# A change to a kernel

A Trainium2 kernel in raw Bass. Each change is traced through the code before it is run; then its result is given, and at the end why.

## The inputs

From the reference program:

~~~python
kernel_name = 'mk_adj_preln_d2_adj_r2_5f3689'
~~~

The reference program's inputs, by name, type and shape:

~~~text
x: float32 [4096, 128]
adj: float32 [4096, 4096]
L0_gnn_weight: float32 [128, 128]
L0_gnn_bias: float32 [128]
L1_gnn_context: float32 [4096, 256]
L1_gnn_W_common: float32 [128, 256]
L1_gnn_w_left: float32 [128]
L1_gnn_b_left: float32 []
L1_gnn_w_right: float32 [128]
L1_gnn_b_right: float32 []
~~~

## The kernel

This version passes the check below. Parts that the changes do not touch are left out, as marked.

~~~python
import math
from contextlib import ExitStack
import concourse.bass as bass
from concourse import mybir
F32 = mybir.dt.float32
F16 = mybir.dt.float16
BF16 = mybir.dt.bfloat16
I8 = mybir.dt.int8
I32 = mybir.dt.int32
F8 = mybir.dt.float8e4
ALU = mybir.AluOpType
ACT = mybir.ActivationFunctionType
AX_X = mybir.AxisListType.X
RMAX = bass.bass_isa.ReduceOp.max
P = 128
Q = 32
NQ = P // Q
L = 4
CH = L * P
XSLOTS = 4
W = L * NQ * 16
RH = L * NQ // 2
HB = 2
HALVES = L // HB
TSLOTS = 4
XT_AHEAD = 4
BESIDE = 8
BESIDE_FIRST = 8
HIGH_BY_ACT = 5
CLIPPED_BY_POOL = 2
LOW, HIGH = range(NQ // 2), range(NQ // 2, NQ)
MIN_NORM2 = 1e-30
MAX_NORM = 1.0 - 1e-5
ARTANH_RIM = 6.103033822758835
ARTANH_CLIP = 1.0 - 1e-7
LN_EPS = 1e-5
SLOPE = 0.2
SCALE = 4096.0
ONES = 2.0 ** -15 * (1.0 + 0x383838 / 2.0 ** 23)
EDGE_SCALE, EDGE_BIAS = -2.0 ** 60, 2.0 ** -80
class Steps:
    def __init__(self, eng, sem, base=0):
        self.eng, self.sem, self.base, self.n = eng, sem, base, 0
    def __call__(self, ins):
        self.n += 1
        ins.then_inc(self.sem, 1)
        self.eng.wait_ge(self.sem, self.base + self.n)
def bass_two_graph_layers(nc, x, adj, weight, bias, context, w_common, w_left, b_left, w_right, b_right, out):
    N, D = x.shape
    C = context.shape[1]
    NK = N // P
    NC = N // CH
    TH = NC * HALVES
    GW = 2 * D + 2
    assert D == P and NC % 2 == 0 and NC >= 4 and w_common.shape == (P, C)
    with ExitStack() as ctx:
        def sb(name, shape, dt):
            return ctx.enter_context(nc.sbuf_tensor(name, shape, dt))
        def sem(name):
            return ctx.enter_context(nc.semaphore(name))
        mask = sb("mask", [P, NC, NK, CH], I8)
        h2_room = sb("h2_room", [P, NK * D * 4], I8)
        XT_BYTES = NK * D * 4
        SLOTS = 4
        assert SLOTS * 2 * L * CH == XT_BYTES and NC == 2 * SLOTS
        phase_1_bytes = XT_BYTES + XSLOTS * CH * L * 4 + TSLOTS * CH * 4
        phase_2_bytes = SLOTS * 2 * L * CH + 2 * NK * GW * 2
        room = sb("room", [P, max(phase_1_bytes, phase_2_bytes) + CH * 4], I8)
        relu_u = sb("relu_u", [P, L, D], F32)
        xk = sb("xk", [P, L, D], F32)
        ident = sb("ident", [P, P], F32)
        r_col = sb("r_col", [P, NK], F32)
        factors = sb("factors", [P, 4, NK], F32)
        a_col, b_col, s1_col, s0_col = (factors[:, n, :] for n in range(4))
        post = sb("post", [P, 64], F32)
        stats = sb("stats", [P, L, 6], F32)
        mv = sb("mv", [P, L, 2], F32)
        powers = sb("powers", [P, 2 * L], F32)
        constants = sb("constants", [P, 5], F32)
        def view(tensor, offset, shape, dt):
            size = {F32: 4, F16: 2, I32: 4, I8: 1, F8: 1}[dt]
            n = 1
            for s in shape:
                n *= s
            v = tensor[:, offset:offset + n * size].bitcast(dt)
            if len(shape) == 2:
                v = v.rearrange("p (a b) -> p a b", a=shape[0])
            if len(shape) == 3:
                v = v.rearrange("p (a b c) -> p a b c", a=shape[0], b=shape[1])
            return v
# ... lines 91 to 102 left out
        G = [view(room, nl_at + w * (gw_bytes + CH * 4), [NK, GW], F16) for w in (0, 1)]
        assert 2 * RH * W * 4 <= gw_bytes and gw_bytes + CH * 4 <= 3 * RH * W * 4
        slot_bytes = 2 * L * CH
        def halves_of(dt, shape):
            n = L * CH
            return ([view(room, at * slot_bytes + half * n, shape, dt) for at in range(SLOTS)] for half in (0, 1))
# ... lines 109 to 113 left out
        h2 = view(h2_room, 0, [NK, D], F32)
        o = 0
        summed = view(h2_room, o, [L, GW], F32)
        o += L * GW * 4
        neg_part = view(h2_room, o, [2, GW], F32)
        o += 2 * GW * 4
        y = view(h2_room, o, [L, D], F32)
        o += L * D * 4
        x1k = view(h2_room, o, [L, D], F32)
        nl = [nl_even, relu_u[:].rearrange("p l d -> p (l d)")]
        scratch = mask[:, :, :, :].rearrange("p c k i -> p (c k i)")
        place = [NC * NK * CH]
        spare_loaded = [view(scratch, (NC - 1) * NK * CH + n * RH * W * 4, [RH, W], F32) for n in range(2)]
        loaded += spare_loaded
        tiles = (NC - 1) * NC
        slot_of = [t % len(loaded) for t in range(tiles)]
        slot_of += [n for n in slot_of[-len(loaded):] if n < XSLOTS] * 2
        before = [max([u for u in range(t) if slot_of[u] == n], default=None) for t, n in enumerate(slot_of)]
        behind = [min([u for u in range(t + 1, len(slot_of)) if slot_of[u] == n], default=None)
                  for t, n in enumerate(slot_of)]
        assert len(slot_of) == NC * NC and NK * CH == len(spare_loaded) * RH * W * 4
        def tmp(shape):
            n = 4
            for d in shape:
                n *= d
            place[0] -= n
            assert place[0] >= NK * CH
            return view(scratch, place[0], shape, F32)
        h = tmp([NK, D])
        cx = tmp([NK, C])
        w_wide, Wc = tmp([2, P]), tmp([C])
        x_in, mx = tmp([NK, D]), tmp([NK, D + 1])
        W_in, WT, b_colv, hb_colv = tmp([D]), tmp([D + 1]), tmp([1]), tmp([1])
        bias_b, hb, b_sq = tmp([D]), tmp([D]), tmp([D])
        hT = tmp([2, L * P])
        stats0, mv0 = tmp([NK, 6]), tmp([NK, 2])
        sv, table_cells = tmp([26, NK]), tmp([5])
        def products_in(t):
            return t.rearrange("p k d -> p (k d)")[:, 0:BESIDE * C].rearrange("p (k c) -> p k c", c=C)
        last_part = NK // BESIDE - 1
        first_products, products = products_in(x_in), products_in(cx[:, last_part * BESIDE:, :])
        spare_at = (NC - 2) * L * D * 4
        def late(shape):
            nonlocal spare_at
            at = spare_at
            spare_at += math.prod(shape) * 4
            assert spare_at <= NK * D * 4
            return view(h2_room, at, shape, F32)
        v_rows, lr, extreme, neg_l = late([2, C]), late([2, NK]), late([2]), late([NK])
        wlr, top_wide, neg_rows = late([4]), late([P]), late([NK])
        assert NK == Q
        ps = ctx.enter_context(nc.psum_tensor("ps", [P, 8, 512], F32))
        acc = [ps[:, 2 * n:2 * n + 2, 0:CH // 2] for n in (0, 1)]
        support, sq1, sq2 = (ps[:, n, :].rearrange("p (l d) -> p l d", l=L) for n in (5, 6, 7))
        ps_hT = [ps[:, 0, :], ps[:, 1, :]]
        ps_mx = [ps[:, n:n + 2, 0:2 * (D + 1)].rearrange("p n (a d) -> p n a d", a=2) for n in (2, 6)]
        fb = ps[:, 4:4 + XT_AHEAD, 0:D]
        ps_v, ps_W, ps_top = ps[:, 4, :], ps[:, 5, 0:P + 1], ps[:, 4, 0:P]
        nl_dram = nc.dram_tensor("neg_left", (NK, P), F32, kind="Internal").ap()
        weights_in, context_weights_in = sem("weights_in"), sem("context_weights_in")
        x_in_sem, cx_in = [sem(f"x_loaded_{s}") for s in range(NC)], [sem(f"context_loaded_{l}") for l in range(L)]
        zeroed, ident_made, powers_made = sem("ident_zeroed"), sem("ident_made"), sem("powers_made")
        adj_in = [sem(f"adj_loaded_{s}") for s in range(len(loaded))]
        block_turned, block_multiplied, half_signed = sem("block_turned"), sem("block_multiplied"), sem("half_signed")
        dve_step, pool_step, weight_heads, weights_summed = (sem("dve_step"), sem("pool_step"), sem("weight_heads"),
                                                            sem("weights_summed"))
        bias_summed, bias_powers, bias_tanh, bias_ready = (sem("bias_summed"), sem("bias_powers"), sem("bias_tanh"),
                                                           sem("bias_ready"))
        small_turned, wt_copied, w_widened = sem("small_turned"), sem("wt_copied"), sem("w_widened")
        spread0_ready, mean0_ready, h_ready = sem("spread0_ready"), sem("mean0_ready"), sem("h_ready")
        clipped, h_squared = sem("clipped"), sem("h_squared")
        hT_turned, hT_copied = sem("hT_turned"), sem("hT_copied")
        mx_done, mx_squared, mx_copied = sem("mx_done"), sem("mx_squared"), sem("mx_copied")
        roots_asked, roots_done = sem("roots_asked"), sem("roots_done")
        act_asked, act_done = sem("act_asked"), sem("act_done")
        tangent_scales, fb_ready, xt_ready = sem("tangent_scales"), sem("fb_ready"), sem("xt_ready")
        v_made, v_copied = sem("v_made"), sem("v_copied")
        beside_step, nl_stored, factors_ready = sem("beside_step"), sem("nl_stored"), sem("factors_ready")
        r_ready, top_ready = sem("r_ready"), sem("top_ready")
        neg_ready, neg_turned = sem("neg_ready"), sem("neg_turned")
        top_widened, top_spread = sem("top_widened"), sem("top_spread")
        exponents_ready, exponentials_done = sem("exponents_ready"), sem("exponentials_done")
        post_step = sem("post_step")
        support_copied, support_turned = sem("support_copied"), sem("support_turned")
        relu_ready, u_squared, relu_squared = sem("relu_ready"), sem("u_squared"), sem("relu_squared")
        sums_ready, norms_ready = sem("sums_ready"), sem("norms_ready")
        shrunk_ready, tanh_ready = sem("shrunk_ready"), sem("tanh_ready")
        xk_loaded, x1_ready, x1_stored = sem("xk_loaded"), sem("x1_ready"), sem("x1_stored")
        var_ready, norm2_ready, h2_ready = sem("var_ready"), sem("norm2_ready"), sem("h2_ready")
        nl_loaded = [sem("nl_loaded_even"), sem("nl_loaded_odd")]
        weight_cols = sem("weight_cols")
        head_ready, rest_ready, rest0_ready = sem("head_ready"), sem("rest_ready"), sem("rest0_ready")
        edges_ready, signs_ready, compared, coded = (sem("edges_ready"), sem("signs_ready"), sem("compared"),
                                                     sem("coded"))
        parts_ready, parts_used = sem("parts_ready"), sem("parts_used")
        rows_summed, neg_scaled, rows_taken = sem("rows_summed"), sem("neg_scaled"), sem("rows_taken")
        recip_ready, summed_read, final_step = sem("recip_ready"), sem("summed_read"), sem("final_step")
        y_relu, rest0_scaled, head0_ready = sem("y_relu"), sem("rest0_scaled"), sem("head0_ready")
        x1_loaded, y_ready, out_stored = sem("x1_loaded"), sem("y_ready"), sem("out_stored")
        def nodes(t):
            return t.rearrange("(l b s q) d -> s b q l d", b=NQ, l=L, q=Q)
        x_n, out_n = nodes(x), nodes(out)
        cx_l = context.rearrange("(l b s q) d -> l b q s d", b=NQ, l=L, q=Q)
        adj_n = adj.rearrange("(h r s q) (l b j) -> s l h b q r j", h=2, r=RH, q=Q, b=NQ, j=W)
        def load_tile(eng, c, tile, quarters):
            n = slot_of[c * NC + tile]
            for b in quarters:
                eng.dma_start(loaded[n][b * Q:(b + 1) * Q], adj_n[c, *run_and_half(c, tile), b]).then_inc(adj_in[n], 16)
        def run_and_half(c, tile):
            return (tile // 2, tile % 2) if isinstance(c, int) and c == 0 else (tile % L, tile // L)
        def blocks_of(c, unit):
            first = unit % L * 2 * L + run_and_half(c, unit // L)[0]
            return first, first + L
        tangent_order = [k for unit in range(NK) if unit // L % 2 == 0 for k in blocks_of(0, unit)]
        def pick(view_, c):
            if isinstance(c, int):
                return view_[c]
            v = view_[bass.ds(c, 1)]
            names = "abdefg"[:len(v.shape) - 1]
            return v.rearrange(f"z {' '.join(names)} -> (z {names[0]}) {' '.join(names[1:])}")
        def chunked(eng, chunk):
            chunk(0, 0)
            chunk(1, 1)
            with eng.Fori(1, NC // 2) as pair:
                chunk(pair * 2, 0)
                chunk(pair * 2 + 1, 1)
        def cols(t, start, n):
            return t[:, start:start + n] if isinstance(start, int) else t[:, bass.ds(start, n)]
        def nl_count(c, parity):
            if isinstance(c, int):
                return 16 * (c // 2 + 1)
            return c * 8 + (8 if parity else 16)
        def slot(c, g):
            return g % SLOTS
        def slot_free(eng, c, g):
            if g >= SLOTS:
                eng.wait_ge(parts_used, c * (NC - 1) + g - SLOTS + 1)
            elif not (isinstance(c, int) and c == 0):
                if g == SLOTS - 1:
                    eng.wait_ge(rows_summed, c * L)
                else:
                    eng.wait_ge(parts_used, c * (NC - 1) - (NC - 1) + g + SLOTS + 1)
        def compared_by_dve(c, g):
            if isinstance(c, int) and c == 0:
                return L if g == 0 else 1
            return HB
        def by_l(t, l, j=None):
            v = t.rearrange("p (s l) d -> p l s d", l=L)[:, l]
            return v if j is None else v[:, j * L:(j + 1) * L]
        def four(g):
            return slice(g * L, (g + 1) * L)
# ... lines 265 to 267 left out
            def load_x_in(g, blocks):
                for b in blocks:
                    sp.dma_start(x_in[b * Q:(b + 1) * Q, four(g)], x_n[g, b]).then_inc(x_in_sem[g], 16)
# ... lines 271 to 274 left out
            def load_context():
                for l in range(L):
                    for b in range(NQ):
                        sp.dma_start(by_l(cx, l)[b * Q:(b + 1) * Q], cx_l[l, b]).then_inc(cx_in[l], 16)
            def load(c):
                for g in range(NC):
                    if c == 0 and g == XSLOTS:
                        load_context()
                        sp.wait_ge(roots_asked, 1)
                    t = c * NC + g
                    if before[t] is not None:
                        sp.wait_ge(block_turned, L * (before[t] + 1))
                    load_tile(sp, c, g, LOW if t >= len(loaded) else (0, 2, 1, 3))
            def neg_left_row(c, parity):
                sp.dma_start(nl[parity], (nl_dram[c * L:(c + 1) * L] if isinstance(c, int) else
                                          nl_dram[bass.ds(c * L, L)]).rearrange("(a l) p -> a (l p)", a=1)
                             .broadcast_to([P, CH])).then_inc(nl_loaded[parity], 16)
# ... lines 292 to 296 left out
            def rows_out(p):
                os = pick(out_n, p)
                for b in range(NQ):
                    sp.dma_start(x1k[b * Q:(b + 1) * Q], os[b]).then_inc(x1_loaded, 16)
                sp.wait_ge(y_ready, p + 1)
                for b in range(NQ):
                    sp.dma_start(os[b], y[b * Q:(b + 1) * Q]).then_inc(out_stored, 16)
            def chunk_of_phase_2(c, parity):
                sp.wait_ge(parts_ready, c * NC - NC)
                neg_left_row(c, parity)
                rows_out(c - 2)
# ... lines 308 to 324 left out
        def _(pool):
# ... lines 326 to 340 left out
            def power(dst, src, exponent):
                n = src.shape[1]
                return nc.gpsimd.tensor_tensor(dst, src, exponent.broadcast_to([P, n]), ALU.pow)
            def square_h(g):
                pool.wait_ge(h_ready, g + 1)
                pool.wait_ge(clipped, g + 1)
                nc.gpsimd.tensor_tensor(x_in[:, four(g), :], h[:, four(g), :], h[:, four(g), :], ALU.mult).then_inc(
                    h_squared, 1)
# ... lines 349 to 363 left out
            def product_of(w, part):
                ks = slice(part * BESIDE, (part + 1) * BESIDE)
                room_of = first_products if part == last_part else products
                side(tt(room_of, cx[:, ks, :], v_rows[:, w, :].unsqueeze(1).broadcast_to([P, BESIDE, C]), ALU.mult))
            def sum_of(w, part):
                ks = slice(part * BESIDE, (part + 1) * BESIDE)
                room_of = first_products if part == last_part else products
                n = C // 2
                while n:
                    dst = room_of[:, :, 0:n] if n > 1 else lr[:, w, ks].unsqueeze(2)
                    side(tt(dst, room_of[:, :, 0:n], room_of[:, :, n:2 * n], ALU.add))
                    n //= 2
            def sums_and_rows():
                tt(r_col[:], lr[:, 1, :], wlr[:, 3:4].broadcast_to([P, NK]), ALU.add).then_inc(r_ready, 1)
                side(tt(lr[:, 0, :], lr[:, 0, :], wlr[:, 2:3].broadcast_to([P, NK]), ALU.add))
                tt(neg_l, constants[:, 2:3].broadcast_to([P, NK]), lr[:, 0, :], ALU.subtract).then_inc(neg_ready, 1)
            def store_rows():
                pool.wait_ge(neg_turned, 1)
                for b in range(NQ):
                    pool.dma_start(nl_dram[:, b * Q:(b + 1) * Q], neg_rows[b * Q:(b + 1) * Q]).then_inc(nl_stored, 16)
            def widen_largest():
                pool.wait_ge(top_ready, 1)
                nc.gpsimd.tensor_copy(top_wide, extreme[:, 0:1].broadcast_to([P, P])).then_inc(top_widened, 1)
            def exponents():
                pool.wait_ge(top_ready, 2)
                R = extreme[:, 1:2].broadcast_to([P, NK])
                side(tt(a_col, lr[:, 0, :], R, ALU.add))
                side(tt(s1_col, r_col[:], R, ALU.subtract))
                side(tt(b_col, a_col, constants[:, 0:1].broadcast_to([P, NK]), ALU.mult))
                side(tt(s0_col, s1_col, constants[:, 0:1].broadcast_to([P, NK]), ALU.mult))
                nc.gpsimd.tensor_scalar(lr[:, 0, :], a_col, 0.0, None, ALU.max)
                side(nc.gpsimd.tensor_scalar(neg_l, a_col, 0.0, SLOPE, ALU.min, ALU.mult))
                side(tt(lr[:, 0, :], lr[:, 0, :], neg_l, ALU.add))
                tt(a_col, a_col, lr[:, 0, :], ALU.subtract).then_inc(exponents_ready, 1)
                tt(b_col, b_col, lr[:, 0, :], ALU.subtract).then_inc(exponents_ready, 1)
            def scaled_weights():
                pool.wait_ge(exponentials_done, 1)
                two = factors[:, 2:4, :].rearrange("p a k -> p (a k)")
                tt(two, two, constants[:, 1:2].broadcast_to([P, 2 * NK]), ALU.mult).then_inc(factors_ready, 1)
            part_order = [last_part] + list(range(last_part))
            turns = [(w, part) for part in part_order for w in range(2)]
            def beside(n):
                w, part = turns[n // 2] if n < 2 * len(turns) else (None, None)
                if part is not None:
                    product_of(w, part) if n % 2 == 0 else sum_of(w, part)
                elif n == 2 * len(turns):
                    sums_and_rows()
                elif n == 2 * len(turns) + 1:
                    store_rows()
                elif n == 2 * len(turns) + 2:
                    widen_largest()
                elif n == 2 * len(turns) + 3:
                    exponents()
            def shrink(p):
                UI, RN, F, VN = (post[:, a:a + L] for a in (8, 12, 20, 24))
                pool.wait_ge(sums_ready, p + 1)
                chain = Steps(pool, post_step, p * POOL_POST)
                chain(nc.gpsimd.tensor_scalar(post[:, 0:8], post[:, 0:8], MIN_NORM2, None, ALU.max))
                chain(tt(post[:, 8:16], post[:, 0:8], powers[:], ALU.pow))
                chain(nc.gpsimd.tensor_scalar(F, UI, ARTANH_RIM, 1.0, ALU.mult, ALU.min))
                tt(VN, F, RN, ALU.mult).then_inc(shrunk_ready, 1)
                chain(tt(post[:, 16:20], post[:, 4:8], powers[:, 0:L], ALU.pow))
            def residual(p):
                INV, TH_, TF, CO = (post[:, a:a + L] for a in (16, 28, 32, 56))
                pool.wait_ge(tanh_ready, p + 1)
                chain = Steps(pool, post_step, p * POOL_POST + 4)
                chain(nc.gpsimd.tensor_scalar(TF, TH_, MAX_NORM, None, ALU.min))
                chain(tt(CO, TF, INV, ALU.mult))
                chain(tt(relu_u[:], relu_u[:], CO.unsqueeze(2).broadcast_to([P, L, D]), ALU.mult))
                pool.wait_ge(xk_loaded, p * (16 * NQ) + 16 * NQ)
                tt(xk[:], relu_u[:], xk[:], ALU.add).then_inc(x1_ready, 1)
            def affine(p):
                pool.wait_ge(var_ready, p + 1)
                chain = Steps(pool, post_step, p * POOL_POST + 7)
                nc.gpsimd.tensor_scalar(post[:, 44:48], mv[:, :, 0], -1.0, None, ALU.mult)
                chain(nc.gpsimd.tensor_scalar(post[:, 40:44], mv[:, :, 1], LN_EPS, None, ALU.add))
                chain(tt(post[:, 48:52], post[:, 40:44], powers[:, 0:L], ALU.pow))
                tt(post[:, 36:40], post[:, 44:48], post[:, 48:52], ALU.mult).then_inc(norm2_ready, 1)
            POOL_POST = 9
            def store_x1(p):
                pool.wait_ge(x1_ready, p + 1)
                for b in range(NQ):
                    pool.dma_start(out_n[p, b], xk[b * Q:(b + 1) * Q]).then_inc(x1_stored, 16)
            def load_x(p):
                if p:
                    pool.wait_ge(x1_stored, p * (16 * NQ))
                    pool.wait_ge(h2_ready, p)
                for b in range(NQ):
                    pool.dma_start(xk[b * Q:(b + 1) * Q], x_n[p, b]).then_inc(xk_loaded, 16)
# ... lines 453 to 492 left out
            def last_steps(c, parity):
                step = Steps(pool, pool_step, c)
                pool.wait_ge(recip_ready, c + 1)
                if not (isinstance(c, int) and c == 0):
                    pool.wait_ge(out_stored, c * (16 * NQ))
                step(nc.gpsimd.tensor_tensor(y, summed[:, :, 0:D], summed[:, :, D:2 * D], ALU.add))
                ins = nc.gpsimd.tensor_tensor(y, y, post[:, 52:52 + L].unsqueeze(2).broadcast_to([P, L, D]), ALU.mult)
                ins.then_inc(summed_read, 1)
                pool.wait_ge(y_relu, c + 1)
                pool.wait_ge(x1_loaded, c * (16 * NQ) + 16 * NQ)
                nc.gpsimd.tensor_tensor(y, y, x1k, ALU.add).then_inc(y_ready, 1)
            last_steps(0, 0)
            last_steps(1, 1)
# ... lines 506 to 510 left out
        def _(pe):
            pe.wait_ge(ident_made, 1)
            pe.wait_ge(weights_in, 16 * 3)
            def turn_h(g):
                pe.wait_ge(h_ready, g + 1)
                pe.wait_ge(clipped, g + 1)
                if g >= 2:
                    pe.wait_ge(hT_copied, g - 1)
                for n in range(L):
                    mm = pe.transpose(ps_hT[g % 2][:, n * P:(n + 1) * P], h[:, g * L + n, :], ident[:])
                mm.then_inc(hT_turned, 1)
            def times_W(g):
                pe.wait_ge(hT_copied, g + 1)
                if g == 0:
                    pe.wait_ge(wt_copied, 1)
                if g >= 2:
                    pe.wait_ge(mx_copied, g - 1)
                    pe.wait_ge(mx_squared, g - 1)
                for n in range(L):
                    mm = pe.matmul(ps_mx[g % 2][:, n // 2, n % 2, :], hT[:, g % 2, n * P:(n + 1) * P], WT, start=True,
                                   stop=True)
                mm.then_inc(mx_done, 1)
# ... lines 533 to 544 left out
            def turn_support(p):
                pe.wait_ge(support_copied, p + 1)
                if not (isinstance(p, int) and p == 0):
                    pe.wait_ge(relu_ready, p)
                    pe.wait_ge(u_squared, p)
                for l in range(L):
                    mm = pe.transpose(support[:, l, :], support_T[:, l * P:(l + 1) * P], ident[:])
                mm.then_inc(support_turned, 1)
            def product(c, parity):
                number = isinstance(c, int)
                if not number or c >= 2:
                    pe.wait_ge(support_copied, c - 1)
                for k in range(NK):
                    pe.wait_ge(block_turned, c * NK + k + 1)
                    if number and c == 0:
                        pe.wait_ge(xt_ready, tangent_order.index(blocks_of(c, k)[1]) + 1)
                    l, h = run_and_half(c, k // L)
                    for j in range(2):
# ... lines 563 to 566 left out
                    mm.then_inc(block_multiplied, 1)
                    if k == 2 and not (number and c == 0):
                        turn_support(c - 1)
                    if k == 3 and c == NC - 1:
# ... lines 571 to 575 left out
            def attend(c, parity):
                number = isinstance(c, int)
                for g in range(NC):
                    pe.wait_ge(parts_ready, c * NC + g + 1)
                    for t in range(L):
                        if g == 0 and not (number and c == 0):
                            pe.wait_ge(rows_taken, c * L + t - L + 1)
                        if g == 0 and number and c == 0:
                            if t == 0:
                                pe.wait_ge(weight_cols, 1)
                            if t == 2:
                                pe.wait_ge(sums_ready, NC)
                        for kk in range(L):
                            k = g * L + kk
                            if number and c == 0 and t == 0:
                                pe.wait_ge(rest_ready, k + 1)
                                pe.wait_ge(rest0_ready, g + 1)
                            for w, part in ((0, neg), (1, pos)):
                                mm = pe.matmul(ps[:, 2 * t + w, 0:GW], part[slot(c, g)][:, kk, t * P:(t + 1) * P],
                                               G[w][:, k, :], start=(k == 0), stop=(k == NK - 1))
                        if g == NC - 1:
                            mm.then_inc(rows_summed, 1)
                        elif t == L - 1:
                            mm.then_inc(parts_used, 1)
            for c_ in range(NC):
                attend(c_, c_ % 2)
        @block.scalar
        def _(act):
            act.dma_start(W_in, weight).then_inc(weights_in, 16)
            act.dma_start(b_colv, bias.rearrange("(d a) -> d a", a=1)).then_inc(weights_in, 16)
            act.dma_start(bias_b, bias.rearrange("(a d) -> a d", a=1).broadcast_to([P, D])).then_inc(weights_in, 16)
            for g in range(HIGH_BY_ACT):
                for b in HIGH:
                    act.dma_start(x_in[b * Q:(b + 1) * Q, four(g)], x_n[g, b]).then_inc(x_in_sem[g], 16)
            def copy_hT(g):
                act.wait_ge(hT_turned, g + 1)
                if g >= 2:
                    act.wait_ge(mx_done, g - 1)
                nc.scalar.activation(hT[:, g % 2, :], ps_hT[g % 2], ACT.Copy).then_inc(hT_copied, 1)
            def copy_mx(g):
                act.wait_ge(mx_done, g + 1)
                nc.scalar.activation(mx[:, four(g), :].rearrange("p (n a) d -> p n a d", a=2), ps_mx[g % 2],
                                     ACT.Copy).then_inc(mx_copied, 1)
                act.wait_ge(h_squared, g + 1)
                nc.scalar.activation(h[:, four(g), :].rearrange("p (n a) d -> p n a d", a=2), ps_mx[g % 2][:, :, :, 0:D],
                                     ACT.Square).then_inc(mx_squared, 1)
            for g in range(NC):
                copy_hT(g)
                if g == 0:
                    act.wait_ge(bias_powers, 1)
                    nc.scalar.activation(post[:, 2:3], post[:, 1:2], ACT.Tanh).then_inc(bias_tanh, 1)
                    act.wait_ge(small_turned, 2)
                    nc.scalar.activation(WT, ps_W, ACT.Copy).then_inc(wt_copied, 1)
                if g >= 1:
                    copy_mx(g - 1)
            copy_mx(NC - 1)
            act.wait_ge(powers_made, 1)
            for n, (asked, count, fn, row, rows, done) in enumerate((
                    (roots_asked, 1, ACT.Sqrt, 5, 3, roots_done), (act_asked, 1, ACT.Ln, 8, 2, act_done),
                    (act_asked, 2, ACT.Tanh, 11, 1, act_done), (roots_asked, 2, ACT.Sqrt, 5, 1, roots_done),
                    (act_asked, 3, ACT.Ln, 8, 2, act_done))):
                nc.scalar.activation(table_cells[:, n:n + 1], powers[:, L:L + 1], fn)
                act.wait_ge(asked, count)
                nc.scalar.activation(sv[:, row:row + rows, :], sv[:, row:row + rows, :], fn).then_inc(done, 1)
                if n == 0:
                    act.wait_ge(v_made, 1)
                    nc.scalar.activation(v_rows.rearrange("p a b -> p (a b)"), ps_v, ACT.Copy).then_inc(v_copied, 1)
            def bias_part(n):
                if n >= XT_AHEAD:
                    act.wait_ge(xt_ready, n - XT_AHEAD + 1)
                k = tangent_order[n]
                nc.scalar.activation(fb[:, n % XT_AHEAD, :], hb, ACT.Copy, scale=sv[:, 14, k:k + 1]).then_inc(
                    fb_ready, 1)
            act.wait_ge(tangent_scales, 1)
            for n in range(XT_AHEAD):
                bias_part(n)
            def post_steps(p):
                row = p * L
                def copy():
                    act.wait_ge(block_multiplied, p * NK + NK)
                    if not (isinstance(p, int) and p == 0):
                        act.wait_ge(support_turned, p)
                    nc.scalar.activation(support_T[:].rearrange("p (h n) -> p h n", h=2), acc_of[0],
                                         ACT.Copy).then_inc(support_copied, 1)
                def squares():
                    act.wait_ge(relu_ready, p + 1)
                    nc.scalar.activation(sq1, support, ACT.Square).then_inc(u_squared, 1)
                    nc.scalar.activation(sq2, relu_u[:], ACT.Square).then_inc(relu_squared, 1)
                def tanh():
                    act.wait_ge(shrunk_ready, p + 1)
                    nc.scalar.activation(post[:, 28:32], post[:, 24:28], ACT.Tanh).then_inc(tanh_ready, 1)
                def normed():
                    act.wait_ge(norm2_ready, p + 1)
                    if isinstance(p, int) and p == NC - 1:
                        act.wait_ge(rest0_ready, 1)
                    for l in range(L):
                        dst = (h2[:, row + l, :] if isinstance(p, int) else
                               h2[:, bass.ds(row + l, 1), :].rearrange("p o d -> p (o d)"))
                        ins = nc.scalar.activation(dst, xk[:, l, :], ACT.Relu, bias=post[:, 36 + l:37 + l],
                                                   scale=post[:, 48 + l:49 + l])
                    ins.then_inc(h2_ready, 1)
                return copy, squares, tanh, normed
            acc_of = [None]
            def signs(c, parity):
                number = isinstance(c, int)
                acc_of[0] = acc[1 - parity]
                steps = {}
                if c >= 1:
                    copy, squares, tanh, _ = post_steps(c - 1)
                    steps = {0: copy, 4: squares, 9: tanh}
                if c >= 2:
                    steps[2] = post_steps(c - 2)[3]
                if c == NC - 1:
                    steps[10] = exponentials
                mc = mask[:, c].rearrange("p (s l) (h i) -> p l h s i", l=L, h=2)
                for half in range(TH):
                    act.wait_ge(block_turned, c * NK + HB * (half + 1))
                    slots = half % HALVES * HB
                    (l, h), s = run_and_half(c, half // HALVES), half % HALVES * L
                    nc.scalar.activation(mc[:, l, h, s:s + L],
                                         turned[:, slots:slots + HB, :].rearrange("p s (j i) -> p (s j) i", j=2),
                                         ACT.Sign, bias=constants[:, 4:5], scale=EDGE_SCALE).then_inc(
                        half_signed, 1)
                    if number and c == 0:
                        for n in range(XT_AHEAD + half * HB, min(NK, XT_AHEAD + (half + 1) * HB)):
                            bias_part(n)
                    if half in steps:
                        steps[half]()
                    if half % HALVES == HALVES - 1:
                        tile = behind[c * NC + half // HALVES]
                        if tile is not None:
                            load_tile(act, tile // NC, tile % NC, HIGH)
            def exponentials():
                act.wait_ge(exponents_ready, 2)
                every = factors[:].rearrange("p a k -> p (a k)")
                nc.scalar.activation(every, every, ACT.Exp).then_inc(exponentials_done, 1)
            for c in range(NC):
                signs(c, c % 2)
            acc_of[0] = acc[1]
            last_copy, last_squares, last_tanh, last_normed = post_steps(NC - 1)
            last_copy()
            post_steps(NC - 2)[3]()
            act.wait_ge(half_signed, NC * TH)
            def heads(g):
                act.wait_ge(h2_ready, g + 1)
                for k in range(g * L, g * L + L):
                    nc.scalar.activation(G[1][:, k, 0:D], h2[:, k, :], ACT.Copy,
                                         scale=s1_col[:, k:k + 1]).then_inc(head_ready, 1)
            def edge_signs(c, parity):
                number = isinstance(c, int)
                for g in range(NC):
                    if number and c == 0:
                        heads(g)
                    if g == (1 if number else 2) and not (number and c == 0):
                        scale_rows(c - 1)
                    if compared_by_dve(c, g) < L:
                        slot_free(act, c, g)
                        if not (number and c == 0) and g == 0 or number and c == 0 and g == 1:
                            act.wait_ge(nl_loaded[parity], nl_count(c, parity))
                        for kk in range(compared_by_dve(c, g), L):
                            k = g * L + kk
                            ins = nc.scalar.activation(signs_of[slot(c, g)][:, kk, :], nl[parity], ACT.Sign,
                                                       scale=-1.0, bias=r_col[:, k:k + 1])
                        ins.then_inc(signs_ready, 1)
                    if number and c == 0 and g == 0:
                        last_squares()
                    if number and c == 0 and g == 2:
                        last_tanh()
                    if number and c == 0 and g == 6:
                        last_normed()
                    if g == NC // 2 and not (number and c == 0):
                        relu_rows(c - 1)
            def relu_rows(p):
                act.wait_ge(summed_read, p + 1)
                nc.scalar.activation(y, y, ACT.Relu).then_inc(y_relu, 1)
            def scale_rows(p):
                for t in range(L):
                    act.wait_ge(rows_summed, p * L + t + 1)
                    if not (isinstance(p, int) and p == 0 and t < 2):
                        act.wait_ge(rows_taken, p * L + t - 1)
                    nc.scalar.activation(neg_part[:, t % 2, :], ps[:, 2 * t, 0:GW], ACT.Copy,
                                         scale=cols(b_col, p * L + t, 1)).then_inc(neg_scaled, 1)
            chunked(act, edge_signs)
            scale_rows(NC - 1)
        @block.vector
        def _(dve):
            v = nc.vector
            step = Steps(dve, dve_step)
            b2 = post[:, 5:6]
            def stats_of_x(g):
                dve.wait_ge(x_in_sem[g], 16 * NQ)
                for k in range(g * L, (g + 1) * L):
                    ins = v.bn_stats(stats0[:, k, :], x_in[:, k, :])
                ins.then_inc(spread0_ready, 1)
            def means_of_x(g):
                dve.wait_ge(spread0_ready, g + 1)
                for k in range(g * L, (g + 1) * L):
                    ins = v.bn_aggr(mv0[:, k, :], stats0[:, k, :])
                ins.then_inc(mean0_ready, 1)
            def bias_squares():
                dve.wait_ge(weights_in, 16 * 3)
                step(v.tensor_tensor(b_sq, bias_b, bias_b, ALU.mult))
                step(v.reduce_sum(post[:, 0:1], b_sq, AX_X))
                v.tensor_scalar(post[:, 0:1], post[:, 0:1], MIN_NORM2, None, ALU.max).then_inc(bias_summed, 1)
            def bias_column():
                dve.wait_ge(bias_tanh, 1)
                step(v.scalar_tensor_tensor(out=post[:, 4:5], in0=post[:, 2:3], scalar=MAX_NORM, in1=post[:, 3:4],
                                            op0=ALU.min, op1=ALU.mult))
                v.tensor_scalar(hb_colv, b_colv, post[:, 4:5], None, ALU.mult).then_inc(bias_ready, 1)
            def bias_rows():
                step(v.tensor_scalar(hb, bias_b, post[:, 4:5], None, ALU.mult))
                step(v.tensor_tensor(b_sq, hb, hb, ALU.mult))
                v.reduce_sum(b2, b_sq, AX_X)
            def inverse_variances():
                dve.wait_ge(mean0_ready, NC)
                step(v.tensor_scalar(sv[:, 0, :], mv0[:, :, 1], LN_EPS, None, ALU.add))
                v.reciprocal(sv[:, 2, :], sv[:, 0, :])
            def turn_block(c, k):
                g, l = k // L, k % L
                if l == 0:
                    t = c * NC + g
                    dve.wait_ge(adj_in[slot_of[t]], 16 * NQ * slot_of[:t + 1].count(slot_of[t]))
                if not (isinstance(c, int) and c == 0 and k < TSLOTS):
                    dve.wait_ge(block_multiplied, c * NK + k - TSLOTS + 1)
                    if k % HB == 0:
                        dve.wait_ge(half_signed, c * TH + (k - TSLOTS) // HB + 1)
                v.transpose(
# ... lines 803 to 805 left out
            def norms_of_h(g):
                dve.wait_ge(h_squared, g + 1)
                v.reduce_sum(sv[:, 7, four(g)], x_in[:, four(g), :], AX_X)
            def norms_of_mx(g):
                dve.wait_ge(mx_squared, g + 1)
                return v.reduce_sum(sv[:, 6, four(g)], h[:, four(g), :], AX_X)
            def clip(g):
                dve.wait_ge(mean0_ready, g + 1)
                for k in range(g * L + CLIPPED_BY_POOL, (g + 1) * L):
                    ins = v.tensor_scalar(h[:, k, :], x_in[:, k, :], mv0[:, k, 0:1], 0.0, ALU.subtract, ALU.max)
                ins.then_inc(clipped, 1)
# ... lines 817 to 839 left out
            step(norms_of_mx(NC - 1))
            HN, MN, P1, X2, T1, T2 = (sv[:, n, :] for n in (5, 6, 10, 12, 13, 14))
            MB = mx[:, :, D]
            def artanh_over(n, inv, dst, cap, asked):
                lo, hi = sv[:, 8, :], sv[:, 9, :]
                p, q, s, m = sv[:, 15, :], sv[:, 20, :], sv[:, 21, :], sv[:, 22, :]
                step(v.tensor_scalar(p, n, cap, None, ALU.min))
                v.tensor_scalar(lo, p, 1.0, None, ALU.add)
                v.tensor_scalar(hi, p, -1.0, 1.0, ALU.mult, ALU.add).then_inc(act_asked, 1)
                step(v.tensor_tensor(q, p, p, ALU.mult))
                step(v.tensor_scalar(s, q, 1.0 / 13, None, ALU.mult))
                for c in (1 / 11, 1 / 9, 1 / 7, 1 / 5, 1 / 3):
                    step(v.scalar_tensor_tensor(out=s, in0=s, scalar=c, in1=q, op0=ALU.add, op1=ALU.mult))
                v.tensor_scalar(m, p, 0.3, None, ALU.is_lt)
                step(v.scalar_tensor_tensor(out=s, in0=s, scalar=1.0, in1=p, op0=ALU.add, op1=ALU.mult))
                dve.wait_ge(act_done, asked)
                step(v.tensor_tensor(lo, lo, hi, ALU.subtract))
                step(v.scalar_tensor_tensor(out=s, in0=lo, scalar=-0.5, in1=s, op0=ALU.mult, op1=ALU.add))
                step(v.tensor_tensor(s, s, m, ALU.mult))
                step(v.scalar_tensor_tensor(out=lo, in0=lo, scalar=0.5, in1=s, op0=ALU.mult, op1=ALU.add))
                step(v.tensor_tensor(dst, lo, inv, ALU.mult))
            step(v.tensor_tensor(HN, sv[:, 7, :], sv[:, 2, :], ALU.mult))
            v.tensor_scalar(sv[:, 5:8, :], sv[:, 5:8, :], MIN_NORM2, None, ALU.max).then_inc(roots_asked, 1)
            turn_block(0, 0)
            dve.wait_ge(roots_done, 1)
            step(v.reciprocal(sv[:, 24:26, :], sv[:, 6:8, :]))
            artanh_over(HN, sv[:, 25, :], T1, ARTANH_CLIP, 1)
            v.tensor_tensor(sv[:, 11, :], T1, MN, ALU.mult).then_inc(act_asked, 1)
            turn_block(0, 1)
            dve.wait_ge(act_done, 2)
            step(v.tensor_scalar(P1, sv[:, 11, :], MAX_NORM, None, ALU.min))
            step(v.tensor_tensor(X2, P1, P1, ALU.mult))
            step(v.tensor_tensor(P1, P1, sv[:, 24, :], ALU.mult))
            XY = sv[:, 16, :]
            step(v.tensor_tensor(XY, P1, MB, ALU.mult))
            step(v.tensor_scalar(XY, XY, 2.0, 1.0, ALU.mult, ALU.add))
            A, B, DEN = sv[:, 17, :], sv[:, 18, :], sv[:, 19, :]
            v.tensor_scalar(A, XY, b2, None, ALU.add)
            v.tensor_scalar(B, X2, -1.0, 1.0, ALU.mult, ALU.add)
            step(v.scalar_tensor_tensor(out=DEN, in0=X2, scalar=b2, in1=XY, op0=ALU.mult, op1=ALU.add))
            step(v.tensor_scalar(DEN, DEN, 1e-15, None, ALU.max))
            step(v.reciprocal(DEN, DEN))
            v.tensor_tensor(B, B, DEN, ALU.mult)
            step(v.tensor_tensor(A, A, P1, ALU.mult))
            step(v.tensor_tensor(A, A, DEN, ALU.mult))
            step(v.tensor_tensor(T1, MN, A, ALU.mult))
            step(v.tensor_tensor(T1, T1, T1, ALU.mult))
            step(v.tensor_tensor(T2, A, B, ALU.mult))
            step(v.tensor_tensor(T2, T2, MB, ALU.mult))
            step(v.scalar_tensor_tensor(out=T1, in0=T2, scalar=2.0, in1=T1, op0=ALU.mult, op1=ALU.add))
            step(v.tensor_tensor(T2, B, B, ALU.mult))
            step(v.scalar_tensor_tensor(out=HN, in0=T2, scalar=b2, in1=T1, op0=ALU.mult, op1=ALU.add))
            v.tensor_scalar(HN, HN, MIN_NORM2, None, ALU.max).then_inc(roots_asked, 1)
            turn_block(0, 2)
            dve.wait_ge(roots_done, 2)
            step(v.reciprocal(sv[:, 24, :], HN))
            artanh_over(HN, sv[:, 24, :], T1, MAX_NORM, 3)
            v.tensor_tensor(T2, B, T1, ALU.mult)
            v.tensor_tensor(T1, A, T1, ALU.mult).then_inc(tangent_scales, 1)
            turn_block(0, 3)
            dve.wait_ge(tangent_scales, 1)
            def tangent(n):
                dve.wait_ge(fb_ready, n + 1)
                k = tangent_order[n]
                v.scalar_tensor_tensor(out=xt[:, n, :], in0=mx[:, k, 0:D], scalar=T1[:, k:k + 1],
                                       in1=fb[:, n % XT_AHEAD, :], op0=ALU.mult, op1=ALU.add).then_inc(xt_ready, 1)
            POST = 1
            def post_steps(p):
                first = isinstance(p, int) and p == 0
                chain = Steps(dve, dve_step, p * POST + step.n)
                def relu():
                    dve.wait_ge(support_turned, p + 1)
                    if not first:
                        dve.wait_ge(x1_ready, p)
                    v.tensor_scalar(relu_u[:], support, 0.0, None, ALU.max).then_inc(relu_ready, 1)
                def sums_u():
                    dve.wait_ge(u_squared, p + 1)
                    v.reduce_sum(post[:, 0:4], sq1, AX_X)
                def sums_relu():
                    dve.wait_ge(relu_squared, p + 1)
                    v.reduce_sum(post[:, 4:8], sq2, AX_X).then_inc(sums_ready, 1)
                def spread(ls):
                    if ls[0] == 0:
                        dve.wait_ge(x1_ready, p + 1)
                    for l in ls:
                        ins = v.bn_stats(stats[:, l, :], xk[:, l, :])
                    if ls[-1] == L - 1:
                        chain(ins)
                def variance():
                    v.memset(post[:, 61:62], 0.0)
                    for l in range(L):
                        ins = v.bn_aggr(mv[:, l, :], stats[:, l, :])
                    ins.then_inc(var_ready, 1)
                return {7: relu, 12: sums_u, 13: sums_relu, 28: lambda: spread((0, 1)), 29: lambda: spread((2, 3)),
                        30: variance}
            def turn(c, parity):
                number = isinstance(c, int)
                steps = {} if number and c == 0 else post_steps(c - 1)
                for k in range(NK):
                    if not (number and c == 0 and k < TSLOTS):
                        turn_block(c, k)
                    if number and c == 0 and k // L % 2 == 0:
                        for k_ in blocks_of(c, k):
                            tangent(tangent_order.index(k_))
                    if k in steps:
                        steps[k]()
                    if c == NC - 2 and k == 6:
                        dve.wait_ge(r_ready, 1)
                        v.reduce_max(extreme[:, 0:1], r_col[:], AX_X).then_inc(top_ready, 1)
                        dve.wait_ge(neg_ready, 1)
                        v.transpose(neg_rows, neg_l).then_inc(neg_turned, 1)
                    if c == NC - 1 and k == 6:
                        dve.wait_ge(top_spread, 1)
                        v.reduce_max(extreme[:, 1:2], ps_top, AX_X).then_inc(top_ready, 1)
            for c in range(NC):
                turn(c, c % 2)
            last = [f for _, f in sorted(post_steps(NC - 1).items())]
            def compare(c, parity, g):
                slot_free(dve, c, g)
                for kk in range(compared_by_dve(c, g)):
                    k = g * L + kk
                    ins = v.tensor_scalar(signs_of[slot(c, g)][:, kk, :], nl[parity], r_col[:, k:k + 1], -1.0,
                                          ALU.is_gt, ALU.mult)
                ins.then_inc(compared, 1)
            ones = constants[:, 3:4].bitcast(I32)
            def edges_of(c, g):
                return mask_words[:, c, g, :] if isinstance(c, int) else mask_words[:, bass.ds(c, 1), g, :].rearrange(
                    "p o w -> p (o w)")
            def part_neg(c, g):
                n = slot(c, g)
                dve.wait_ge(compared, c * NC + g + 1)
                if compared_by_dve(c, g) < L:
                    dve.wait_ge(signs_ready, c * NC + g)
                v.scalar_tensor_tensor(out=neg_words[n], in0=edges_of(c, g), scalar=ones, in1=neg_words[n],
                                       op0=ALU.bitwise_and, op1=ALU.bitwise_and).then_inc(coded, 1)
            def part_pos(c, g):
                n = slot(c, g)
                dve.wait_ge(coded, c * NC + g + 1)
                v.scalar_tensor_tensor(out=pos_words[n], in0=edges_of(c, g), scalar=ones, in1=neg_words[n],
                                       op0=ALU.bitwise_and, op1=ALU.bitwise_xor).then_inc(parts_ready, 1)
# ... lines 980 to 997 left out
            def rests(g):
                for k in range(g * L, g * L + L):
                    dve.wait_ge(head_ready, k + 1)
                    v.scalar_tensor_tensor(out=G[1][:, k, D:2 * D], in0=h2[:, k, :], scalar=s1_col[:, k:k + 1],
                                           in1=G[1][:, k, 0:D], op0=ALU.mult, op1=ALU.subtract).then_inc(
                        rest_ready, 1)
            def split(c, parity):
                number = isinstance(c, int)
                first = number and c == 0
                if not first:
                    dve.wait_ge(nl_loaded[parity], nl_count(c, parity))
                    compare(c, parity, 0)
                for g in range(NC):
# ... lines 1011 to 1018 left out
                    if first:
                        for _ in range({0: 2, 3: 3}.get(g, 0)):
                            last.pop(0)()
                    if g == (0 if number and c == 1 else 1) and not first:
                        take_rows(c - 1)
            def take(p, t):
                if t == 0 and not (isinstance(p, int) and p == 0):
                    dve.wait_ge(summed_read, p)
                dve.wait_ge(neg_scaled, p * L + t + 1)
                v.scalar_tensor_tensor(out=summed[:, t, :], in0=ps[:, 2 * t + 1, 0:GW],
                                       scalar=cols(a_col, p * L + t, 1), in1=neg_part[:, t % 2, :],
                                       op0=ALU.mult, op1=ALU.add).then_inc(rows_taken, 1)
            def take_rows(p):
                for t in range(L):
                    take(p, t)
                dve.wait_ge(rows_taken, p * L + L)
                v.tensor_tensor(post[:, 56:60], summed[:, :, 2 * D], summed[:, :, 2 * D + 1], ALU.add).then_inc(
                    weights_summed, 1)
                dve.wait_ge(weights_summed, p + 1)
                v.reciprocal(post[:, 52:56], post[:, 56:60]).then_inc(recip_ready, 1)
            chunked(dve, split)
            final = Steps(dve, final_step)
            for l in range(0, L, 2):
# ... lines 1042 to 1046 left out
                dve.wait_ge(rows_taken, (NC - 1) * L + l + 2)
                v.tensor_tensor(post[:, 56 + l:58 + l], summed[:, two, 2 * D], summed[:, two, 2 * D + 1], ALU.add)
                final(v.tensor_tensor(y[:, two], summed[:, two, 0:D], summed[:, two, D:2 * D], ALU.add))
                final(v.reciprocal(post[:, 52 + l:54 + l], post[:, 56 + l:58 + l]))
                for n in (l, l + 1):
                    ins = v.tensor_scalar(y[:, n], y[:, n], post[:, 52 + n:53 + n], 0.0, ALU.mult, ALU.max)
                final(ins)
                dve.wait_ge(x1_loaded, NC * (16 * NQ))
                v.tensor_tensor(y[:, two], y[:, two], x1k[:, two], ALU.add).then_inc(y_ready, 1)
_INS = ['x', 'adj', 'L0_gnn_weight', 'L0_gnn_bias', 'L1_gnn_context', 'L1_gnn_W_common', 'L1_gnn_w_left',
        'L1_gnn_b_left', 'L1_gnn_w_right', 'L1_gnn_b_right']
_OUTS = [((4096, 128), 'float32')]
def kernel(**inputs):
# ... lines 1060 to 1065 left out
    for name in _INS:
# ... lines 1067 to 1070 left out
        args.append(nc.dram_tensor(f"in_{name}_dram", a.shape, _mybir.dt.from_np(a.dtype), kind="ExternalInput").ap())
    for i, (shape, dtype) in enumerate(_OUTS):
        dt = _mybir.dt.from_np(_np.dtype(dtype))
        args.append(nc.dram_tensor(f"out_{i}_dram", shape, dt, kind="ExternalOutput").ap())
# ... lines 1075 to 1078 left out
~~~

## The check

Each version is built for the chip and then run in the instruction-level simulator with its race detector on. The run must end, and the outputs must be finite and agree with the reference within bounds. A version can fail by a data race, a semaphore race, a deadlock, NaN or inf, wrong values, a read of memory that it has not written, or a refusal by the build. The simulator fills memory that was never written with NaN and refuses most reads of bytes that still belong to an earlier tile.

## Change 1, to the kernel above

~~~diff
--- before.py
+++ after.py
@@ -23,7 +23,8 @@
 HB = 2
 HALVES = L // HB
 TSLOTS = 4
-XT_AHEAD = 4
+XT_AHEAD = 8
+FB_BANKS = 4
 BESIDE = 8
 BESIDE_FIRST = 8
 HIGH_BY_ACT = 5
@@ -167,7 +168,7 @@
         support, sq1, sq2 = (ps[:, n, :].rearrange("p (l d) -> p l d", l=L) for n in (5, 6, 7))
         ps_hT = [ps[:, 0, :], ps[:, 1, :]]
         ps_mx = [ps[:, n:n + 2, 0:2 * (D + 1)].rearrange("p n (a d) -> p n a d", a=2) for n in (2, 6)]
-        fb = ps[:, 4:4 + XT_AHEAD, 0:D]
+        fb = [ps[:, 4 + n % FB_BANKS, n // FB_BANKS * D:(n // FB_BANKS + 1) * D] for n in range(XT_AHEAD)]
         ps_v, ps_W, ps_top = ps[:, 4, :], ps[:, 5, 0:P + 1], ps[:, 4, 0:P]
         nl_dram = nc.dram_tensor("neg_left", (NK, P), F32, kind="Internal").ap()
         weights_in, context_weights_in = sem("weights_in"), sem("context_weights_in")
@@ -644,7 +645,7 @@
                 if n >= XT_AHEAD:
                     act.wait_ge(xt_ready, n - XT_AHEAD + 1)
                 k = tangent_order[n]
-                nc.scalar.activation(fb[:, n % XT_AHEAD, :], hb, ACT.Copy, scale=sv[:, 14, k:k + 1]).then_inc(
+                nc.scalar.activation(fb[n % XT_AHEAD], hb, ACT.Copy, scale=sv[:, 14, k:k + 1]).then_inc(
                     fb_ready, 1)
             act.wait_ge(tangent_scales, 1)
             for n in range(XT_AHEAD):
@@ -902,7 +903,7 @@
                 dve.wait_ge(fb_ready, n + 1)
                 k = tangent_order[n]
                 v.scalar_tensor_tensor(out=xt[:, n, :], in0=mx[:, k, 0:D], scalar=T1[:, k:k + 1],
-                                       in1=fb[:, n % XT_AHEAD, :], op0=ALU.mult, op1=ALU.add).then_inc(xt_ready, 1)
+                                       in1=fb[n % XT_AHEAD], op0=ALU.mult, op1=ALU.add).then_inc(xt_ready, 1)
             POST = 1
             def post_steps(p):
                 first = isinstance(p, int) and p == 0
~~~

### Trace

1. Hunks in order.
   - Constants: `XT_AHEAD` goes from 4 to 8, and `FB_BANKS = 4` is new.
   - `fb`: from a `[P, 4, D]` view of PSUM banks 4 to 7 to a list of eight `[P, 128]` views, bank `4 + n % 4`, columns `n // 4 * 128` onward.
   - `bias_part`: ACT's destination becomes `fb[n % XT_AHEAD]`; `fb_ready` and `xt_ready` thresholds move with the constant.
   - `tangent`: DVE's `in1` becomes `fb[n % XT_AHEAD]`.

2. Shapes and bounds. Views 0 to 3 lie in banks 4, 5, 6, 7 at columns 0:128. Views 4 to 7 lie in the same banks at 128:256. A bank holds 512 fp32 values, so all fit. The indexed view is `[P, 128]`, matching `hb` and `mx[:, k, 0:D]`. ACT writes fp32 to PSUM, and DVE has one PSUM tensor input beside SBUF `mx`; both are legal. All names used are defined before use.

3. Is every view written before it is read? `tangent(n)` has `dve.wait_ge(fb_ready, n + 1)`, and ACT increments once per `bias_part(n)`. The prologue `for n in range(XT_AHEAD)` now writes 0 to 7. In chunk 0 the range starts at `XT_AHEAD + half * HB`: half 0 gives 8, 9; half 5 gives 18, 19; half 11 gives 30, 31; half 12 gives an empty range. With `NK` = 32, all numbers 0 to 31 are issued once, in order. Contents are supplied in time.

4. Can the changed threshold lock ACT and DVE? Half h waits for at most `xt_ready` = (9 + 2h) - 8 + 1 = 2h + 2. Formerly the larger number was 5 + 2h, with threshold (5 + 2h) - 4 + 1 = 2h + 2 too. Half 0 needs 2, supplied by `tangent` 0 and 1 at k = 0, which need only prologue views. Half 4 needs 10: tangents 8 and 9 run at k = 8, whose `turn_block` needs `half_signed` 3, already given by half 2. The last nonempty half, 11, needs 24, given at k = 19, which needs `half_signed` (19 - 4) // 2 + 1 = 8 if checked. No cycle appears, and all `fb_ready` values come sooner than the tangents need them.

5. Is a view overwritten before its reader ends? Number 8 reuses view 0 after `act.wait_ge(xt_ready, 1)`, hence after `tangent(0)` completed. Number 31 reuses view 7 after `xt_ready` 24, hence after tangent 23. By bytes, each reuse is ordered.

6. Do earlier or later tenants of banks 4 to 7 meet the new columns? `ps_v` in bank 4, `ps_W` in bank 5 and `ps_mx[1]` in banks 6 and 7 are read by ACT itself before it reaches `act.wait_ge(tangent_scales, 1)`. Later `support`, `sq1`, `sq2` follow the products of chunk 0, which wait on `xt_ready` up to 32. These neighbours stay separated.

7. Byte ownership is not the whole matter in PSUM. The Trainium skill's page "PSUM — Partial Sum Buffer" states that ScalarE and VectorE accesses to one bank and quadrant at once collide, even at disjoint columns, so the guard must be by bank. Which bank partners can overlap? Numbers n and n + 4 share a bank and all four quadrants.

8. Prologue by hand. ACT passes `tangent_scales` and issues numbers 0 to 7 without another wait, since `if n >= XT_AHEAD` is false. Number 0 completes: `fb_ready` = 1. DVE, having passed its own `dve.wait_ge(tangent_scales, 1)`, starts `tangent(0)`, reading bank 4 columns 0:128. ACT writes number 4 to bank 4 columns 128:256. ACT waits for no `xt_ready`, and `tangent(0)` waits only for `fb_ready` 1, not 5. Neither direction is ordered. The same holds for 1 and 5 in bank 5, 2 and 6 in bank 6, 3 and 7 in bank 7.

9. Steady state: number 8 writes bank 4 after `xt_ready` 1, while `tangent(4)` reads bank 4 under `fb_ready` 5. Number 12 needs `xt_ready` 5, and its partner `tangent(8)` is again not covered; at the end, number 31 needs 24 while `tangent(27)` in bank 7 is open. With the old constant, number 4 waited for `xt_ready` 1, so the wait that released a view also released its bank; at 8 it releases only columns. The sign activations and block transposes between them carry no ordering of these pairs in the printed lines.

10. Weighing: shapes, values, write-before-read and liveness all close. The unordered ACT write and DVE read in bank 4, numbers 4 and 0, is met first, right after the tangent scales, and repeats on every bank. The partly omitted `turn_block` and `product` lines cannot order ACT's prologue, which is printed whole. The forecast is a PSUM bank conflict between ScalarE and VectorE.

Verdict before the run: it fails with a data race (chance of passing: 6 in 100).

### Result

The version failed with a data race.

~~~text
PsumBankConflict: PSUM bank conflict (core 0): DVE READ(ps) and the earlier Activation WRITE(ps) both use PSUM bank 4, partitions 0-31, and nothing orders them: the earlier instruction is Activation instruction #55 and engine DVE is only synchronized with Activation instructions through #51.
Prior Instruction I-4361 : ACT Activation out=[dt.float32@ps_set+2176:[[4096, 128], [1, 128]]] in=[dt.float32@mask_set+11229:[[32768, 128], [1, 128]], 0, dt.float32@mask_set+9453:[[32768, 128], [1, 1]], 0] func=ActivationFunctionType.Copy  update:S[fb_ready]++1
Current Instruction I-5488 : DVE TensorScalarPtr wait:S[fb_ready]>=1 out=[dt.float32@room_set:[[14848, 128], [1, 128]]] in=[dt.float32@mask_set+11744:[[32768, 128], [1, 128]], dt.float32@mask_set+9405:[[32768, 128], [1, 1]], dt.float32@ps_set+2048:[[4096, 128], [1, 128]]] op0=AluOpType.mult reverse0=False op1=AluOpType.add reverse1=False apply_transpose=False is_tensor_scalar_addr=False is_scalar_tensor_tensor=True is_tensor_tensor_scan=False negate_second_output=False  update:S[xt_ready]++1
~~~

## Trying a fix

Step 8 found it: ACT's write at `ps_set+2176` is number 4, DVE's read at `ps_set+2048` is `tangent(0)`, both bank 4, with only `fb_ready` 1 awaited. `tangent(n)` must also await number n + 4; an ACT-side wait would undo the eight-deep lead.

~~~diff
--- before.py
+++ after.py
@@ -901,5 +901,5 @@
             dve.wait_ge(tangent_scales, 1)
             def tangent(n):
-                dve.wait_ge(fb_ready, n + 1)
+                dve.wait_ge(fb_ready, min(n + 1 + FB_BANKS, NK))
                 k = tangent_order[n]
                 v.scalar_tensor_tensor(out=xt[:, n, :], in0=mx[:, k, 0:D], scalar=T1[:, k:k + 1],
~~~

Each bank now alternates in order: write n + 4, `tangent(n)`, write n + 8, `tangent(n + 4)`; the existing `xt_ready` wait supplies the other direction. The risk is deadlock. The tightest cases are `tangent` 6 and 7, 14 and 15, 22 and 23, which need halves 1, 5 and 9, hence `block_turned` 4, 12 and 20; those blocks are turned just before. The cap at 32 closes the tail, so passing is likely. Chance of passing: 92 in 100.

The patched version passed the check.

The run confirms that awaiting number n + 4 clears the conflicts without a deadlock; the patched version was not run on a chip. It cures the fault and keeps the eight views. It gives up the start of `tangent(n)` on its own view alone: until the tail, DVE waits for four more ACT writes. The forecast's `block_turned` counts likely hold, but the increment lies in left-out lines of `turn_block`.

## Why change 1 failed

The rule that decides is that ScalarE and VectorE may not use one PSUM bank and quadrant at once, whatever the columns; the Trainium skill's "PSUM — Partial Sum Buffer" gives it. Before the change each of the four views owned a bank, so the `xt_ready` wait that freed a view freed its bank.

That page measures ScalarE writes against VectorE reads at disjoint columns: an error notification and mostly wrong reads, while a write that collides only with a read landed intact. On a chip, the failing version would risk that error and wrong values in `xt` whenever the two accesses overlap in time; it was not run there.

The trace in hindsight. The forecast was right. Step 7 decided it by guarding PSUM per bank instead of per byte, and step 8 named the exact pair. One detail of step 1 is false: only the `xt_ready` threshold moves with the constant, while `dve.wait_ge(fb_ready, n + 1)` does not contain it and stays as it was. Steps 3 and 8 use the unchanged `n + 1`, so the forecast does not suffer.

Recounted: the highest threshold in half h is 2h + 2 under both constants; half 11 needs 24, which the tangents at k = 19 supply; number 31 and `tangent(27)` share bank 7. The failing run settles only the bank 4 pair in the prologue. The pairs in banks 5 to 7 and the steady-state pairs of step 9 were not reported by it, and step 9's claim about block transposes rests partly on left-out `turn_block` lines. The patched version orders all these pairs, since `tangent(n)` there waits until number n + 4 is written.

To carry over. When a PSUM ring between ScalarE and VectorE is deepened by packing more views into the same banks, check that the waits order every access of one engine against every access of the other in the same bank and quadrant, and not just the reuse of the view being overwritten.
